# A change to a kernel

A Trainium2 kernel in raw Bass. Each change is traced through the code before it is run; then its result is given, and at the end why.

## The inputs

The reference program's inputs, by name, type and shape:

~~~text
x: float32 [1, 2048, 256]
ctx_1024: float32 [1, 1601, 256]
mask_BxSxS2_ik1: int32 [1, 2048, 1601]
L0_attn_wq: float32 [256, 256]
L0_attn_w_down: float32 [256, 128]
L0_attn_wk_up: float32 [128, 256]
L0_attn_wv_up: float32 [128, 256]
L0_attn_wo: float32 [256, 256]
L0_xattn_Wq: float32 [1024, 256]
L0_xattn_bq: float32 [1024]
L0_xattn_Wk: float32 [1024, 256]
L0_xattn_bk: float32 [1024]
L0_xattn_Wv: float32 [1024, 256]
L0_xattn_bv: float32 [1024]
L0_xattn_Wo: float32 [256, 1024]
L0_xattn_bo: float32 [256]
L0_ffn_weight: float32 [256, 256]
L0_ffn_ln_gamma: float32 [256]
L0_ffn_ln_beta: float32 [256]
~~~

## The kernel

This version passes the check below. Parts that the changes do not touch are left out, as marked.

~~~python
from contextlib import ExitStack
import concourse.bass as bass
from concourse import mybir
F32 = mybir.dt.float32
BF16 = mybir.dt.bfloat16
I32 = mybir.dt.int32
U32 = mybir.dt.uint32
ALU = mybir.AluOpType
ACT = mybir.ActivationFunctionType
AX_X = mybir.AxisListType.X
ReduceOp = bass.bass_isa.ReduceOp
P = 128
T, E = 2048, 256
EC = E // P
H, D = 16, 16
HALF = D // 2
TILES = T // P
BLK = 512
NB = T // BLK
TPB = BLK // P
PAGE = 64
G = 4
NG = H // G
VW = D + 1
LN_EPS = 1e-5
ATTN_SCALE = float(D) ** -0.5
NEG_BIG = -1e30
Q_PIECES = [0, 0, 0, 1, 1, 2]
K_PIECES = [0, 1, 2, 0, 1, 0]
TERM_ROWS = D * len(Q_PIECES)
SHIFT_ROWS = 2
STACK = TERM_ROWS + SHIFT_ROWS
# ... lines 33 to 40 left out
def banks(psum, first, n=1):
    return psum[:, first * BLK:(first + n) * BLK]
def project(nc, ctx, io, keep, psum):
    def sb(name, shape, dt=F32):
        return ctx.enter_context(nc.sbuf_tensor(name, shape, dt))
    def sem(name):
        return ctx.enter_context(nc.semaphore(name))
    x, ident, v_all = keep["x"], keep["ident"], keep["v_all"]
# ... lines 49 to 52 left out
    cos = sb("cos", [P, NB, BLK])
    sin = sb("sin", [P, NB, BLK])
# ... lines 55 to 61 left out
    xn_t = sb("xn_t", [P, EC, BLK])
    lat_t = sb("lat_t", [P, BLK])
    prod_a = sb("prod_a", [P, 4, BLK])
    prod_b = sb("prod_b", [P, 4, BLK])
    rot = sb("rot", [P, 4, BLK])
    rest = sb("rest", [P, 4, BLK])
    piece = [sb(f"piece{n}", [P, 4, BLK], BF16) for n in range(3)]
    x_bank = [banks(psum, 0), banks(psum, 1)]
    lat_bank = banks(psum, 2)
    v_bank = [banks(psum, 2), banks(psum, 3)]
    qk_bank = [[banks(psum, 4), banks(psum, 5)], [banks(psum, 6), banks(psum, 7)]]
# ... lines 73 to 76 left out
    const_ready = sem("const_ready")
# ... lines 78 to 95 left out
    with nc.Block() as block:
        @block.sync
        def _(sp):
# ... lines 99 to 103 left out
            with sp.Fori(0, NB) as tb:
                for n in range(3):
                    for u in range(4):
                        sp.wait_ge(piece_done[n], tb * 4 + u + 1)
                        dst = io["pieces"][u // 2, tb, n, u % 2].rearrange("f h t -> h f t")
                        sp.dma_start(dst, piece[n][:, u, :]).then_inc(piece_sent[n], 16)
            for n in range(3):
                sp.wait_ge(piece_sent[n], 16 * 4 * NB)
        @block.gpsimd
        def _(pool):
            nc.gpsimd.memset(ident[:, :], 0.0).then_inc(ident_ready, 1)
            nc.gpsimd.memset(minus_half[:, :], -0.5).then_inc(const_ready, 1)
            nc.gpsimd.memset(v_all[:, :, :, D:VW], 1.0).then_inc(const_ready, 1)
            nc.gpsimd.memset(keep["mask_row"][:, :], 0.0).then_inc(const_ready, 1)
            nc.gpsimd.memset(keep["ones"][:, :], 1.0).then_inc(const_ready, 1)
            pool.wait_ge(ident_ready, 1)
            nc.gpsimd.affine_select(out=ident[:, :], in_=ident[:, :], compare_op=ALU.not_equal, fill=1.0,
                                    base=0, pattern=[[-1, P]], channel_multiplier=1).then_inc(ident_ready, 1)
# ... lines 122 to 127 stand in the diff
                pool.wait_ge(var_done, tb + 1)
                nc.gpsimd.tensor_tensor(rstd[:, :], var[:, :], minus_half[:, :], ALU.pow).then_inc(rstd_done, 1)
            def rotate(tb):
                for u in range(4):
                    pool.wait_ge(prod_done, tb * 8 + 2 * u + 2)
                    pool.wait_ge(piece_done[0], tb * 4)
                    pool.wait_ge(rest_done, tb * 4)
                    op = ALU.add if u % 2 else ALU.subtract
                    nc.gpsimd.tensor_tensor(rot[:, u, :], prod_a[:, u, :], prod_b[:, u, :], op).then_inc(rot_done, 1)
                pool.wait_ge(piece_sent[2], tb * 64)
# ... lines 138 to 142 left out
            pool.wait_ge(const_ready, 6)
            norm(0)
            with pool.Fori(0, NB - 1) as tb:
# ... lines 146 to 149 left out
        def _(dve):
            def norm(tb):
# ... lines 152 to 155 left out
                dve.sem_inc(waits_met, 1)
# ... lines 157 to 160 left out
                for k in range(TPB):
                    nc.vector.tensor_scalar(xn[:, k, :], x[:, tb * TPB + k, :], mv[:, k, 0:1], rstd[:, k:k + 1],
                                            ALU.subtract, ALU.mult).then_inc(xn_ready, 1)
            def rotate(tb):
                dve.wait_ge(rot_done, tb * 4)
                for s in range(2):
                    dve.wait_ge(qk_ready, tb * 2 + s + 1)
                    even, odd = qk_bank[s]
                    for u, a, b in ((2 * s, cos, sin), (2 * s + 1, sin, cos)):
                        nc.vector.tensor_tensor(prod_a[:, u, :], even, a[:, tb, :], ALU.mult).then_inc(prod_done, 1)
                        nc.vector.tensor_tensor(prod_b[:, u, :], odd, b[:, tb, :], ALU.mult).then_inc(prod_done, 1)
# ... lines 172 to 179 left out
            with dve.Fori(0, NB - 1) as tb:
# ... lines 181 to 184 left out
        def _(act):
            for name, tile in (("cos", cos), ("sin", sin)):
                table = io[name].rearrange("f (b t) -> f (b t)", t=BLK)
                src = bass.AP(table.tensor, 0, [[0, H], [T, HALF], [1, T]])
                act.dma_start(tile[:, :, :].rearrange("p b t -> p (b t)"), src).then_inc(rope_loaded, 16)
            def project_copies(tb):
# ... lines 191 to 197 left out
                for k in range(2):
                    act.wait_ge(v_ready, tb * 2 + k + 1)
                    for n in range(2):
                        src = v_bank[k][:, n * E:(n + 1) * E].rearrange("p (h d) -> p h d", h=H)
                        nc.scalar.activation(v_all[:, tb * TPB + 2 * k + n, :, 0:D], src,
                                             ACT.Copy).then_inc(v_copied, 1)
            def cut(tb):
                for n, src, made in ((0, rot, rot_done), (1, rest, rest_done)):
                    act.wait_ge(piece_sent[n], tb * 64)
                    if n:
                        act.wait_ge(piece_done[2], tb * 4)
                    for u in range(4):
                        act.wait_ge(made, tb * 4 + u + 1)
                        nc.scalar.activation(piece[n][:, u, :], src[:, u, :], ACT.Copy).then_inc(piece_done[n], 1)
            act.wait_ge(const_ready, 3)
            project_copies(0)
            with act.Fori(0, NB - 1) as tb:
                project_copies(tb + 1)
                cut(tb)
            cut(NB - 1)
        @block.tensor
        def _(pe):
            pe.wait_ge(ident_ready, 2)
            pe.wait_ge(w_loaded, 64)
            with pe.Fori(0, NB) as tb:
                pe.wait_ge(xn_ready, tb * TPB + TPB)
                pe.wait_ge(xt_copied, tb * EC)
                for c in range(EC):
                    for k in range(TPB):
                        last = nc.tensor.transpose(x_bank[c][:, k * P:(k + 1) * P], xn[:, k, c * P:(c + 1) * P],
                                                   ident[:, :])
# ... lines 229 to 236 left out
                    last = nc.tensor.matmul(v_bank[k // 2][:, (k % 2) * E:(k % 2 + 1) * E],
                                            lat_t[:, k * P:(k + 1) * P], w_v[:, :], start=True, stop=True)
                    if k % 2:
                        last.then_inc(v_ready, 1)
                pe.wait_ge(prod_done, tb * 8)
                for n in range(2):
                    for c in range(EC):
                        last = nc.tensor.matmul(qk_bank[0][n], w_q[:, c, n::2], xn_t[:, c, :],
                                                start=c == 0, stop=c == EC - 1)
                last.then_inc(qk_ready, 1)
# ... lines 247 to 253 stand in the diff
    for r in range(TPB):
        keys = P * (r + 1)
        per = BLK // keys
        per = per if G % per == 0 else 1
        units += [[(h + n, r, b, keys, n * keys) for n in range(per)] for h in range(0, G, per)]
    return units
def attend(nc, ctx, io, keep, psum):
    def sb(name, shape, dt=F32):
        return ctx.enter_context(nc.sbuf_tensor(name, shape, dt))
    def sem(name):
        return ctx.enter_context(nc.semaphore(name))
    ident, v_all, attn = keep["ident"], keep["v_all"], keep["attn"]
    mask_row, ones = keep["mask_row"], keep["ones"]
    q_stack = sb("q_stack", [P, NB, H, BLK], BF16)
# ... lines 268 to 286 stand in the diff
    neg_max_done = sem("neg_max_done")
    shift_done = sem("shift_done")
# ... lines 289 to 304 stand in the diff
        stream += [("unit", k, n) for n in range(len(units[b]))]
        if k:
            stream.insert(len(stream) - len(units[b]) + TURN_LAG, ("turn", k - 1, 0))
    stream.append(("turn", len(order) - 1, 0))
    def cut(k):
        if k + 2 >= len(order):
# ... lines 311 to 333 stand in the diff
        for g in range(LOOPED, NG):
            body(b, g)
    with nc.Block() as block:
        @block.sync
        def _(sp):
            def load(b):
                d = [io["pieces"][s, b] for s in range(2)]
                row = H * BLK
                for n, rows in ((0, 3), (1, 2), (2, 1)):
                    at = sum(D * Q_PIECES.count(m) for m in range(n))
                    src = bass.AP(d[0].tensor, d[0].offset + n * D * row, [[0, rows], [row, D], [1, row]])
                    dst = q_stack[at:at + D * rows, b, :, :].rearrange("p h t -> p (h t)")
                    sp.dma_start(dst, src).then_inc(stack_loaded[b], 16)
                for at, rows in ((0, 3), (3, 2), (5, 1)):
                    src = bass.AP(d[1].tensor, d[1].offset, [[row, D * rows], [1, row]])
                    dst = k_stack[D * at:D * (at + rows), b, :, :].rearrange("p h t -> p (h t)")
                    sp.dma_start(dst, src).then_inc(stack_loaded[b], 16)
            def send_shift(b, g):
                sp.wait_ge(shift_done, index(b, g) * 2 + 2)
                for n in range(SHIFT_ROWS):
                    dst = q_stack[TERM_ROWS + n:TERM_ROWS + n + 1, b, bass.ds(g * G, G), :]
                    sp.dma_start(dst, shift[:, n, :]).then_inc(shift_sent, 16)
            load(0)
            for b in range(NB):
                if b + 1 < NB:
                    load(b + 1)
                with sp.Fori(0, NG) as g:
                    send_shift(b, g)
            sp.wait_ge(shift_sent, 16 * SHIFT_ROWS * NG * NB)
        @block.gpsimd
        def _(pool):
            one_bits = 0x3F803F80
# ... lines 366 to 397 stand in the diff
                            dve.wait_ge(neg_max_done, index(b, g))
                        unit = units[b][n]
                        h, r, c, keys, _ = unit[0]
                        m = len(unit)
                        src = bank[:, 0:m * keys].rearrange("p (m k) -> p m k", m=m)
                        nc.vector.tensor_reduce(part_max[:, h:h + m, r, c:c + 1], src, axis=AX_X,
                                                op=ALU.max).then_inc(m_read, 1)
                        if n == len(units[b]) - 1:
# ... lines 406 to 412 stand in the diff
                        dve.wait_ge(shift_done, index(b, g) * 2 + 1)
                        nc.vector.tensor_tensor(shift[:, 1, :], rows, shift[:, 0, :],
# ... lines 415 to 464 stand in the diff
                            last = nc.tensor.matmul(out, q_stack[0:TERM_ROWS, b, g * G + h, r * P:(r + 1) * P],
# ... lines 466 to 531 stand in the diff
    def sem(name):
        return ctx.enter_context(nc.semaphore(name))
    x, attn, ident = keep["x"], keep["attn"], keep["ident"]
    ctx_t, w_qk, bias_c, v_out = keep["ctx_t"], keep["w_qk"], keep["bias_c"], keep["v_out"]
    x2_t, row_fill, w_tern = keep["x2_t"], keep["row_fill"], keep["w_tern"]
    wo = sb("wo", [P, EC, E])
    cw_q = sb("cw_q", [P, HC, E + 1])
    cw_k = sb("cw_k", [P, HC, E])
    cw_v = sb("cw_v", [P, HC, E])
    cw_o = sb("cw_o", [P, HC, E])
    b_k = sb("b_k", [P, HC])
# ... lines 543 to 553 left out
    attn_t = sb("attn_t", [P, EC, BLK])
# ... lines 555 to 563 left out
    a_bank = [banks(psum, 0), banks(psum, 1)]
    y_bank = [banks(psum, 2), banks(psum, 3)]
    n_bank = [banks(psum, 4), banks(psum, 5)]
    w_bank = [banks(psum, 6), banks(psum, 7)]
# ... lines 568 to 595 left out
    V_FIRST = 7
    V_PAIRS = -(-S2_TILES // 2)
    N_W = V_FIRST + V_PAIRS
    with nc.Block() as block:
        @block.sync
        def _(sp):
# ... lines 602 to 610 left out
            sp.dma_start(b_o[:, :], bass.AP(io["bo"].tensor, 0, [[0, P], [1, E]])).then_inc(cross_w_loaded, 16)
# ... lines 612 to 614 left out
        def _(pool):
# ... lines 616 to 618 left out
            def stage(tb):
                pool.wait_ge(a_ready, tb * EC)
                nc.gpsimd.tensor_copy(attn_s[:, :, :], attn[:, bass.ds(tb * TPB, TPB), :]).then_inc(staged, 1)
            def norm(tb):
# ... lines 623 to 628 left out
                tiles = x[:, bass.ds(tb * TPB, TPB), :]
                bias = row_b[:, :].unsqueeze(1).to_broadcast([P, TPB, E])
                nc.gpsimd.tensor_tensor(tiles, tiles, bias, ALU.add).then_inc(bias_added, 1)
            stage(0)
            with pool.Fori(0, NB - 1) as tb:
                stage(tb + 1)
# ... lines 635 to 639 left out
        def _(dve):
# ... lines 641 to 646 left out
            def block_of_tiles(tb):
                for k in range(2):
                    dve.wait_ge(y_ready, tb * 2 + k + 1)
                    tiles = x[:, bass.ds(tb * TPB + 2 * k, 2), :]
# ... lines 651 to 653 left out
                dve.sem_inc(waits_met, 1)
# ... lines 655 to 658 left out
                dve.sem_inc(waits_met, 1)
# ... lines 660 to 663 left out
                for k in range(TPB):
                    nc.vector.tensor_scalar(xn[:, k, :], x[:, tb * TPB + k, :], mv[:, k, 0:1], rstd[:, k:k + 1],
                                            ALU.subtract, ALU.mult).then_inc(xn_ready, 1)
                for k in range(TPB):
                    dve.wait_ge(xn_ready, tb * TPB + k + 1)
                    dve.wait_ge(dot_done, tb * TPB + k)
                    nc.vector.tensor_tensor_reduce(out=dump[:, :], in0=xn[:, k, :], in1=row_w[:, 0:E], scale=1.0,
                                                   scalar=row_w[:, E:E + 1], op0=ALU.mult, op1=ALU.add,
                                                   accum_out=dots[:, k:k + 1]).then_inc(dot_done, 1)
                dve.wait_ge(dot_done, tb * TPB + TPB)
                nc.vector.tensor_scalar(row_fill[:, bass.ds(tb * TPB, TPB)], dots[:, :], -1.0, X_FILL,
                                        ALU.mult, ALU.add).then_inc(fill_done, 1)
            rows()
            dve.wait_ge(row_done, 2)
            with dve.Fori(0, NB) as tb:
# ... lines 679 to 683 left out
            nc.vector.tensor_scalar(keep["beta"][:, :], abs_all[:, :], 1.0 / (E * E), None, ALU.mult).then_inc(limit_done, 1)
            dve.wait_ge(limit_done, 1)
            nc.vector.tensor_scalar(limit[:, 0:1], keep["beta"][:, :], FFN_EPS, 0.5, ALU.add, ALU.mult).then_inc(limit_done, 1)
            nc.vector.tensor_scalar(limit[:, 1:2], keep["beta"][:, :], FFN_EPS, -0.5, ALU.add, ALU.mult).then_inc(limit_done, 1)
# ... lines 688 to 693 left out
        def _(act):
            def out(n, dst, src):
                act.wait_ge(w_ready, n + 1)
                nc.scalar.activation(dst, src, ACT.Copy).then_inc(w_copied, 1)
# ... lines 698 to 703 left out
            for n in range(V_PAIRS):
                src = w_bank[(V_FIRST + n) % 2]
                for m in range(2):
                    j = 2 * n + m
                    if j < S2_TILES:
                        rows = P if j < S2_TILES - 1 else S2_TAIL
                        act.wait_ge(w_ready, V_FIRST + n + 1)
                        done = nc.scalar.activation(v_out[0:rows, j, :], src[0:rows, m * E:(m + 1) * E], ACT.Copy)
                done.then_inc(w_copied, 1)
# ... lines 713 to 722 left out
            with act.Fori(0, NB - 1) as tb:
# ... lines 724 to 727 left out
        def _(pe):
# ... lines 729 to 741 left out
            for e in range(HC):
                last = nc.tensor.matmul(w_bank[0][:, 0:E + 1], b_k[:, e:e + 1].to_broadcast([P, P]), cw_q[:, e, :],
# ... lines 744 to 746 left out
            for e in range(HC):
                last = nc.tensor.matmul(w_bank[1][:, 0:E], b_v[:, e:e + 1].to_broadcast([P, P]), cw_o[:, e, :],
# ... lines 749 to 757 left out
            for n in range(V_PAIRS):
# ... lines 759 to 761 left out
                for j in range(2 * n, min(2 * n + 2, S2_TILES)):
                    keys = P if j < S2_TILES - 1 else S2_TAIL
                    dst = w_bank[(V_FIRST + n) % 2][0:keys, (j % 2) * E:(j % 2 + 1) * E]
                    for c in range(EC):
                        last = nc.tensor.matmul(dst, ctx_t[:, c, j * P:j * P + keys], w_vo[:, c, :],
# ... lines 767 to 769 left out
            def output(tb):
                pe.wait_ge(staged, tb + 1)
                pe.wait_ge(a_copied, tb * EC)
                for c in range(EC):
                    for k in range(TPB):
                        last = nc.tensor.transpose(a_bank[c][:, k * P:(k + 1) * P], attn_s[:, k, c * P:(c + 1) * P],
                                                   ident[:, :])
# ... lines 777 to 799 left out
def cross(nc, ctx, io, keep, psum):
    def sb(name, shape, dt=F32):
        return ctx.enter_context(nc.sbuf_tensor(name, shape, dt))
    def sem(name):
        return ctx.enter_context(nc.semaphore(name))
    x, ident = keep["x"], keep["ident"]
# ... lines 806 to 808 left out
    zeros = sb("zeros_s2", [P, S2])
# ... lines 810 to 813 left out
    rsum = sb("rsum_x", [P, 2])
# ... lines 815 to 825 left out
    scale = sb("scale3", [P, 1])
# ... lines 827 to 832 left out
    t_bank = [banks(psum, 4), banks(psum, 5)]
# ... lines 834 to 844 left out
    exp_done = sem("exp_done3")
    t_ready = sem("t_ready3")
# ... lines 847 to 849 left out
    rsum_done = sem("rsum_done3")
# ... lines 851 to 861 left out
    def pairs(engine, body, first=None):
# ... lines 863 to 867 left out
    with nc.Block() as block:
        @block.sync
        def _(sp):
            sp.dma_start(gamma[:, :], bass.AP(io["gamma"].tensor, 0, [[0, P], [1, E]])).then_inc(rows_loaded, 16)
            sp.dma_start(beta[:, :], bass.AP(io["beta"].tensor, 0, [[0, P], [1, E]])).then_inc(rows_loaded, 16)
# ... lines 873 to 880 left out
        def _(pool):
            nc.gpsimd.memset(zeros[:, :], 0.0).then_inc(set_done, 1)
# ... lines 883 to 885 left out
            def body(i, h, last):
                if not last:
                    pool.wait_ge(t_ready, i * NCH)
# ... lines 889 to 897 left out
                nc.gpsimd.tensor_tensor(rr[:, :], ra[:, :], ra[:, :], ALU.mult).then_inc(pool_step, 1)
                pool.wait_ge(pool_step, n + 3)
                nc.gpsimd.tensor_tensor(vb[:, :], rr[:, :], mv[:, 1:2], ALU.mult).then_inc(pool_step, 1)
# ... lines 901 to 905 left out
                nc.gpsimd.tensor_tensor(scale[:, :], ra[:, :], rb[:, :], ALU.mult).then_inc(pool_step, 1)
                pool.wait_ge(xn3_done, i)
                pool.wait_ge(z_done, i + 1)
                nc.gpsimd.tensor_tensor(zg[:, :], z[:, :], gamma[:, :], ALU.mult).then_inc(zg_done, 1)
                pool.wait_ge(zg_done, i + 1)
                nc.gpsimd.tensor_tensor(x3[:, bass.ds(i, 1), :].rearrange("p o e -> p (o e)"), zg[:, :], beta[:, :], ALU.add).then_inc(xn3_done, 1)
            pool.wait_ge(rows_loaded, 32)
            nc.gpsimd.tensor_tensor(e[:, 0, :], zeros[:, :], row_fill[:, 0:1].to_broadcast([P, S2]),
                                    ALU.add).then_inc(filled, 1)
            pool.wait_ge(filled, 1)
            pairs(pool, body)
        @block.vector
        def _(dve):
            def take(i, h):
# ... lines 920 to 922 left out
                dve.sem_inc(waits_met, 1)
# ... lines 924 to 927 left out
                nc.vector.tensor_scalar(neg[:, h:h + 1], neg[:, h:h + 1], -X_SCALE, None,
                                        ALU.mult).then_inc(max_done, 1)
            def body(i, h, last):
                for n, (j, m) in enumerate(CHUNKS):
                    if n % 2:
                        rows = P if n < NCH - 1 else S2_TAIL
                        dve.wait_ge(y_ready, i)
                        dve.wait_ge(t_ready, i * NCH + n + 1)
                        nc.vector.tensor_copy(p_t[0:rows, j:j + m, :].rearrange("p j q -> p (j q)"),
                                              t_bank[1][0:rows, 0:m * P]).then_inc(t_copied_v, 1)
                if not last:
                    take(i + 1, 1 - h)
                dve.wait_ge(exp_done, i + 1)
                nc.vector.reciprocal(rsum[:, h:h + 1], esum[:, h:h + 1]).then_inc(rsum_done, 1)
                dve.wait_ge(rsum_done, i + 1)
                dve.wait_ge(y_ready, i + 1)
                nc.vector.scalar_tensor_tensor(out=x[:, i, :], in0=y_bank[:, 0:E], scalar=rsum[:, h:h + 1],
                                               in1=x[:, i, :], op0=ALU.mult, op1=ALU.add).then_inc(x_added, 1)
                dve.wait_ge(x_added, i + 1)
                dve.sem_inc(waits_met, 1)
# ... lines 948 to 950 left out
                dve.sem_inc(waits_met, 1)
# ... lines 952 to 954 left out
                nc.vector.tensor_scalar(z[:, :], x[:, i, :], mv[:, 0:1], scale[:, :],
                                        ALU.subtract, ALU.mult).then_inc(z_done, 1)
                dve.wait_ge(xn3_done, i + 1)
                nc.vector.tensor_reduce(abs_max[:, bass.ds(i, 1)], x3[:, i, :], axis=AX_X, op=ALU.max,
                                        apply_absolute_value=True).then_inc(abs_done, 1)
            take(0, 0)
            pairs(dve, body)
        @block.scalar
        def _(act):
# ... lines 964 to 968 left out
            def exponential(i, h):
                act.wait_ge(max_done, 2 * i + 2)
                nc.scalar.activation(e[:, h, :], e[:, h, :], ACT.Exp, scale=X_SCALE, bias=neg[:, h:h + 1],
                                     accum_out=esum[:, h:h + 1]).then_inc(exp_done, 1)
            def body(i, h, last):
                if not last:
                    prepare(i + 1, 1 - h)
                for n, (j, m) in enumerate(CHUNKS):
                    if n % 2 == 0:
                        act.wait_ge(y_ready, i)
                        act.wait_ge(t_ready, i * NCH + n + 1)
                        nc.scalar.activation(p_t[:, j:j + m, :].rearrange("p j q -> p (j q)"),
                                             t_bank[0][:, 0:m * P], ACT.Copy).then_inc(t_copied_a, 1)
                if not last:
                    act.wait_ge(rsum_done, i)
# ... lines 984 to 986 left out
            pairs(act, body)
        @block.tensor
        def _(pe):
            def score(i, h):
                pe.wait_ge(qc_copied, i * EC)
                for c in range(EC):
                    for k in range(EC):
                        last = nc.tensor.matmul(q_bank[:, c * P:(c + 1) * P], w_qk[:, k, c * P:(c + 1) * P],
                                                x2_t[:, k, :, :].rearrange("p b t -> p (b t)")[:, bass.ds(i * P, P)],
# ... lines 996 to 999 left out
                for c0 in range(0, S2, BLK):
                    c1 = min(c0 + BLK, S2)
# ... lines 1002 to 1005 left out
            def body(i, h, last):
                if not last:
                    score(i + 1, 1 - h)
                pe.wait_ge(exp_done, i + 1)
                for n, (j0, m) in enumerate(CHUNKS):
# ... lines 1011 to 1015 left out
                    for j in range(j0, j0 + m):
                        keys = P if j < S2_TILES - 1 else S2_TAIL
                        last_t = nc.tensor.transpose(t_bank[n % 2][0:keys, (j - j0) * P:(j - j0 + 1) * P],
                                                     e[:, h, j * P:j * P + keys], ident[:, :])
                    last_t.then_inc(t_ready, 1)
                pe.wait_ge(x_added, i)
                for n, (j0, m) in enumerate(CHUNKS):
# ... lines 1023 to 1026 left out
                    for j in range(j0, j0 + m):
                        keys = P if j < S2_TILES - 1 else S2_TAIL
                        mm = nc.tensor.matmul(y_bank[:, 0:E], p_t[0:keys, j, :], v_out[0:keys, j, :],
# ... lines 1030 to 1032 left out
            pairs(pe, body)
def feed(nc, ctx, io, keep, psum):
    def sb(name, shape, dt=F32):
        return ctx.enter_context(nc.sbuf_tensor(name, shape, dt))
    def sem(name):
        return ctx.enter_context(nc.semaphore(name))
    x, x3, ident, w_tern = keep["x"], keep["x3"], keep["ident"], keep["w_tern"]
# ... lines 1040 to 1046 left out
    xq_t = sb("xq_t", [P, EC, BLK])
    y = sb("y", [P, 2, TPB, E])
    x_bank = [banks(psum, 0), banks(psum, 1)]
    y_bank = [banks(psum, 2), banks(psum, 3)]
# ... lines 1051 to 1060 left out
    with nc.Block() as block:
        @block.sync
        def _(sp):
# ... lines 1064 to 1070 left out
        def _(pool):
# ... lines 1072 to 1074 left out
        def _(dve):
            nc.vector.tensor_reduce(top[:, :], keep["abs_max"][:, :], axis=AX_X, op=ALU.max).then_inc(top_done, 1)
            dve.wait_ge(top_everywhere, 1)
            nc.vector.reciprocal(to_q[:, :], top_all[:, :]).then_inc(factor_done, 1)
            nc.vector.tensor_tensor(back_1[:, :], top_all[:, :], keep["beta"][:, :], ALU.mult).then_inc(factor_done, 1)
            dve.wait_ge(factor_done, 2)
            nc.vector.tensor_scalar(to_q[:, :], to_q[:, :], QB, None, ALU.mult).then_inc(factor_done, 1)
            nc.vector.tensor_scalar(back[:, :], back_1[:, :], 1.0 / QB, None, ALU.mult).then_inc(factor_done, 1)
# ... lines 1083 to 1088 left out
            def add(tb):
                if tb >= 2:
                    dve.wait_ge(y_sent[tb % 2], tb // 2 * 16)
                for k in range(TPB):
                    dve.wait_ge(y_ready, tb * 2 + k // 2 + 1)
                    nc.vector.scalar_tensor_tensor(out=y[:, tb % 2, k, :], in0=y_bank[k // 2][:, (k % 2) * E:(k % 2 + 1) * E],
                                                   scalar=back[:, :], in1=x[:, tb * TPB + k, :],
                                                   op0=ALU.mult, op1=ALU.add).then_inc(y_added, 1)
# ... lines 1097 to 1102 left out
        def _(act):
            act.wait_ge(factor_done, 4)
            for tb in range(NB):
                act.wait_ge(xq_done, tb)
                nc.scalar.activation(scaled[:, :, :], x3[:, tb * TPB:(tb + 1) * TPB, :], ACT.Copy,
                                     scale=to_q[:, :]).then_inc(scaled_done, 1)
# ... lines 1109 to 1113 left out
        def _(pe):
            for tb in range(NB):
                pe.wait_ge(xq_done, tb + 1)
                pe.wait_ge(xt_copied, tb * EC)
                for c in range(EC):
                    for k in range(TPB):
                        last = nc.tensor.transpose(x_bank[c][:, k * P:(k + 1) * P], xq[:, k, c * P:(c + 1) * P],
                                                   ident[:, :])
# ... lines 1122 to 1131 left out
def build(nc, io):
    with ExitStack() as outer:
        def sb(name, shape, dt=F32):
            return outer.enter_context(nc.sbuf_tensor(name, shape, dt))
        psum = outer.enter_context(nc.psum_tensor("psum", [P, 8 * BLK], F32))
        keep = {"x": sb("x_sb", [P, TILES, E]), "ident": sb("ident", [P, P])}
        with ExitStack() as own:
            def sbo(name, shape, dt=F32):
                return own.enter_context(nc.sbuf_tensor(name, shape, dt))
            keep["attn"] = sbo("attn", [P, TILES, E])
            with ExitStack() as early:
# ... lines 1143 to 1149 stand in the diff
                with ExitStack() as ctx:
                    attend(nc, ctx, io, keep, psum)
            keep["x2_t"] = sbo("x2_t", [P, EC, NB, BLK])
            keep["row_fill"] = sbo("row_fill", [P, TILES])
            keep["ctx_t"] = sbo("ctx_t", [P, EC, S2])
            keep["w_qk"] = sbo("w_qk", [P, EC, E])
            keep["bias_c"] = sbo("bias_c", [P, EC])
            keep["v_out"] = sbo("v_out", [P, S2_TILES, E])
            keep["w_tern"] = sbo("w_tern", [P, EC, E])
            keep["beta"] = sbo("beta", [P, 1])
            keep["abs_max"] = sbo("abs_max", [P, TILES])
            with ExitStack() as ctx:
                fold(nc, ctx, io, keep, psum)
            keep["x3"] = keep["attn"]
            with ExitStack() as ctx:
                cross(nc, ctx, io, keep, psum)
            with ExitStack() as ctx:
                feed(nc, ctx, io, keep, psum)
def rope_tables():
    import numpy as np
    inv = 1.0 / 10000.0 ** (np.arange(0, D, 2, dtype=np.float32) / D)
# ... lines 1171 to 1173 left out
def kernel(x, ctx_1024, mask_BxSxS2_ik1, L0_attn_wq, L0_attn_w_down, L0_attn_wk_up, L0_attn_wv_up, L0_attn_wo,
# ... lines 1175 to 1190 left out
    io = {name: nc.dram_tensor("in_" + name, a.shape, mybir.dt.from_np(a.dtype), kind="ExternalInput").ap()
          for name, a in arrays.items()}
    io["pieces"] = nc.dram_tensor("pieces", (2, NB, 3, 2, HALF, H, BLK), BF16, kind="Internal").ap()
    io["out"] = nc.dram_tensor("out", (T, E), F32, kind="ExternalOutput").ap()
# ... lines 1195 to 1197 left out
~~~

## The check

Each version is built for the chip and then run in the instruction-level simulator with its race detector on. The run must end, and the outputs must be finite and agree with the reference within bounds. A version can fail by a data race, a semaphore race, a deadlock, NaN or inf, wrong values, a read of memory that it has not written, or a refusal by the build. The simulator fills memory that was never written with NaN and refuses most reads of bytes that still belong to an earlier tile.

## Change 1, to the kernel above

~~~diff
--- before.py
+++ after.py
@@ -122,6 +122,7 @@
             nc.gpsimd.memset(eps[:, :], LN_EPS).then_inc(const_ready, 1)
             pool.wait_ge(const_ready, 5)
             nc.gpsimd.memset(keep["mask_row"][0:1, 0:PAGE], NEG_BIG).then_inc(const_ready, 1)
+            nc.gpsimd.memset(keep["mask_row"][0:1, P:P + PAGE], NEG_BIG).then_inc(const_ready, 1)
             def norm(tb):
                 pool.wait_ge(mv_done, tb * TPB + TPB)
                 nc.gpsimd.tensor_tensor(var[:, :], mv[:, :, 1], eps[:, :], ALU.add).then_inc(var_done, 1)
@@ -247,7 +248,7 @@
                 for n in range(2):
                     last = nc.tensor.matmul(qk_bank[1][n], w_k[:, n::2], lat_t[:, :], start=True, stop=True)
                 last.then_inc(qk_ready, 1)
-TURN_LAG = 2
+TURN_LAG = 3
 AHEAD = [(10, 10), (8, 10), (12, 10), (18, 10)]
 def max_units(b):
     units = [[(h, r, c, BLK, 0)] for c in range(b) for r in range(TPB) for h in range(G)]
@@ -268,19 +269,16 @@
     k_stack = sb("k_stack", [P, NB, H, BLK], BF16)
     v_group = sb("v_group", [P, TILES, G, VW])
     probs = sb("probs", [P, 2, G, BLK])
-    zeros = sb("zeros", [P, PAGE])
     out_t = sb("out_t", [P, NG, BLK])
     part_max = sb("part_max", [P, G, TPB, NB])
     neg_max = sb("neg_max", [P, G * TPB])
     shift = sb("shift", [G * TPB, SHIFT_ROWS, P], BF16)
-    rsum = sb("rsum", [P, NG, TPB, G])
+    rsum = sb("rsum", [P, TPB, G])
     s_bank = [banks(psum, h) for h in range(G)]
-    m_bank = [banks(psum, 4), banks(psum, 5)]
-    o_bank = banks(psum, 6)
-    t_bank = [banks(psum, n) for n in (7, 4, 5, 6)]
+    o_bank = banks(psum, 4)
+    m_bank = [banks(psum, n) for n in (5, 6, 7)]
     stack_loaded = [sem(f"stack_loaded{b}") for b in range(NB)]
     one_rows_set = sem("one_rows_set")
-    zeros_set = sem("zeros_set")
     o_cleared = sem("o_cleared")
     m_ready = sem("m_ready")
     m_read = sem("m_read")
@@ -289,16 +287,14 @@
     shift_sent = sem("shift_sent")
     s_ready = sem("s_ready")
     exp_done = sem("exp_done")
-    hidden = sem("hidden")
     v_staged = sem("v_staged")
     pv_done = sem("pv_done")
     o_copied = sem("o_copied")
-    t_ready = sem("t_ready")
+    o_turned = sem("o_turned")
     rsum_done = sem("rsum_done")
-    attn_done = sem("attn_done")
+    out_done = sem("out_done")
     units = [max_units(b) for b in range(NB)]
     steps = [TPB * (b + 1) for b in range(NB)]
-    per_m = [len(u) + 1 for u in units]
     order = [(b, g) for b in range(NB) for g in range(NG)]
     stream = []
     for k, (b, _) in enumerate(order):
@@ -311,23 +307,43 @@
             return len(stream)
         b, g = order[k + 2]
         return stream.index(("unit", k + 2, 0)) + AHEAD[b][min(g, 1)] + 1
-    def m_part(b, g):
+    parts = [stream[:cut(-1)]]
+    for k, (b, g) in enumerate(order):
+        part = stream[cut(k - 1):cut(k)]
+        done = {NG - 2: [k - 2, k - 1] + ([k - 3] if b else []), NG - 1: [k - 1]}.get(g, [])
+        for n, kk in enumerate(sorted(done)):
+            part.insert(len(part) * (n + 2) // (len(done) + 2), ("out", kk, 0))
+        parts.append(part)
+    parts.append([("out", len(order) - 1, 0)])
+    starts = [sum(len(p) for p in parts[:n]) for n in range(len(parts))]
+    part_banks = [[1 if n == len(p) - 1 and n % 3 == 0 else n % 3 for n in range(len(p))] for p in parts]
+    bank_of = sum(part_banks, [])
+    def since(n, at):
+        at += starts[n]
+        return next((d for d in range(1, at + 1) if bank_of[at - d] == bank_of[at]), None)
+    LOOPED = NG - 2
+    def entries_of(b, g):
         static = isinstance(g, int)
         k = b * NG + (g if static else 0)
-        first, last = cut(k - 1) if k >= 0 else 0, cut(k)
-        for at in range(first, last):
-            what, kk, n = stream[at]
+        for at, (what, kk, n) in enumerate(parts[k + 1]):
             if static:
-                yield what, *order[kk], n, at, m_bank[at % 2]
+                yield what, *order[kk], n, starts[k + 1] + at, since(k + 1, at), m_bank[part_banks[k + 1][at]]
             else:
-                yield what, b, g + (kk - b * NG), n, g * per_m[b] + at, m_bank[at % 2]
+                nearest = min(since(k + 1 + i, at) for i in range(LOOPED))
+                yield (what, b, g + (kk - k), n, g * len(parts[k + 1]) + (starts[k + 1] + at), nearest,
+                       m_bank[part_banks[k + 1][at]])
     def s_base(b, g):
         return g * steps[b] + NG * sum(steps[:b])
     def index(b, g):
         return g + NG * b
     def first_col(b, s):
         return max(0, s - TPB * b) * P
-    LOOPED = NG - 2
+    def following(b, g):
+        if not isinstance(g, int) or g + 1 < NG:
+            return b, g + 1
+        return (b + 1, 0) if b + 1 < NB else None
+    def chunks_before(b, g):
+        return g * (b + 1) + NG * sum(range(b + 1))
     def groups(engine, b, body):
         with engine.Fori(0, LOOPED) as g:
             body(b, g)
@@ -366,32 +382,29 @@
             def set_ones(b):
                 rows = k_stack[TERM_ROWS:STACK, b, :, :].rearrange("p h t -> p (h t)").bitcast(U32)
                 nc.gpsimd.memset(rows, one_bits).then_inc(one_rows_set, 1)
-            def group(b, g):
-                pool.wait_ge(one_rows_set, min(b + 2, NB))
-                pool.wait_ge(pv_done, s_base(b, g))
-                nc.gpsimd.tensor_copy(v_group[:, 0:steps[b], :, :],
-                                      v_all[:, 0:steps[b], bass.ds(g * G, G), :]).then_inc(v_staged, 1)
-                for s in range(TPB * b, steps[b]):
-                    pool.wait_ge(v_staged, index(b, g) + 1)
-                    pool.wait_ge(exp_done, (s_base(b, g) + s + 1) * G)
-                    col = first_col(b, s)
-                    zero = zeros[PAGE:P, :].unsqueeze(1).to_broadcast([P - PAGE, G, PAGE])
-                    nc.gpsimd.tensor_tensor(probs[PAGE:P, s % 2, :, col:col + PAGE], zero, zero,
-                                            ALU.mult).then_inc(hidden, 1)
-            nc.gpsimd.memset(zeros[:, :], 0.0).then_inc(zeros_set, 1)
-            pool.wait_ge(zeros_set, 1)
+            def stage(b, g, c):
+                nc.gpsimd.tensor_copy(v_group[:, c * TPB:(c + 1) * TPB, :, :],
+                                      v_all[:, c * TPB:(c + 1) * TPB, bass.ds(g * G, G), :]).then_inc(v_staged, 1)
             set_ones(0)
             for b in range(NB):
                 if b + 1 < NB:
-                    pool.wait_ge(hidden, NG * TPB * b)
+                    if b:
+                        pool.wait_ge(v_staged, chunks_before(b, 0))
                     set_ones(b + 1)
-                with pool.Fori(0, NG) as g:
-                    group(b, g)
+                pool.wait_ge(one_rows_set, min(b + 2, NB))
+                for c in range(b + 1):
+                    if 0 < b and c < b:
+                        pool.wait_ge(pv_done, s_base(b, 0) - steps[b - 1] + (c + 1) * TPB)
+                    stage(b, 0, c)
+                with pool.Fori(1, NG) as g:
+                    for c in range(b + 1):
+                        pool.wait_ge(pv_done, s_base(b, g) + ((c + 1) * TPB - steps[b]))
+                        stage(b, g, c)
         @block.vector
         def _(dve):
             nc.vector.memset(o_bank, 0.0).then_inc(o_cleared, 1)
             def maxima(entries):
-                for what, b, g, n, at, bank in entries:
+                for what, b, g, n, at, _, bank in entries:
                     dve.wait_ge(m_ready, at + 1)
                     if what == "unit":
                         if n == 0:
@@ -406,7 +419,7 @@
                             dve.wait_ge(m_read, at + 1)
                             nc.vector.tensor_reduce(neg_max[:, :], part_max[:, :, :, 0:b + 1], axis=AX_X, op=ALU.max,
                                                     negate=True).then_inc(neg_max_done, 1)
-                    else:
+                    elif what == "turn":
                         dve.wait_ge(shift_sent, index(b, g) * 16 * SHIFT_ROWS)
                         rows = bank[0:G * TPB, 0:P]
                         nc.vector.tensor_copy(shift[:, 0, :], rows).then_inc(shift_done, 1)
@@ -415,50 +428,52 @@
                                                 ALU.subtract).then_inc(shift_done, 1)
                         dve.wait_ge(shift_done, index(b, g) * 2 + 2)
                         dve.sem_inc(m_read, 1)
-            maxima(m_part(0, -1))
+                    else:
+                        if index(b, g):
+                            dve.wait_ge(out_done, index(b, g))
+                        view = bank.rearrange("p (r h w) -> p r h w", r=TPB, h=G)
+                        nc.vector.reciprocal(rsum[:, :, :], view[:, :, :, D]).then_inc(rsum_done, 1)
+                        dve.wait_ge(rsum_done, index(b, g) + 1)
+                        dst = attn[:, TPB * b:TPB * (b + 1), g * G * D:(g + 1) * G * D]
+                        nc.vector.tensor_tensor(dst.rearrange("p r (h d) -> p r h d", h=G), view[:, :, :, 0:D],
+                                                rsum[:, :, :].unsqueeze(3).to_broadcast([P, TPB, G, D]),
+                                                ALU.mult).then_inc(out_done, 1)
+                        dve.wait_ge(out_done, index(b, g) + 1)
+                        dve.sem_inc(m_read, 1)
+            maxima(entries_of(0, -1))
             for b in range(NB):
-                groups(dve, b, lambda b, g: maxima(m_part(b, g)))
-                for g in range(NG):
-                    dve.wait_ge(t_ready, index(b, g) + 1)
-                    view = t_bank[g].rearrange("p (r h w) -> p r h w", r=TPB, h=G)
-                    if b:
-                        dve.wait_ge(attn_done, NG * b)
-                    nc.vector.reciprocal(rsum[:, g, :, :], view[:, :, :, D]).then_inc(rsum_done, 1)
-                for g in range(NG):
-                    dve.wait_ge(rsum_done, index(b, g) + 1)
-                    view = t_bank[g].rearrange("p (r h w) -> p r h w", r=TPB, h=G)
-                    dst = attn[:, TPB * b:TPB * (b + 1), g * G * D:(g + 1) * G * D]
-                    nc.vector.tensor_tensor(dst.rearrange("p r (h d) -> p r h d", h=G), view[:, :, :, 0:D],
-                                            rsum[:, g, :, :].unsqueeze(3).to_broadcast([P, TPB, G, D]),
-                                            ALU.mult).then_inc(attn_done, 1)
+                groups(dve, b, lambda b, g: maxima(entries_of(b, g)))
+            maxima(entries_of(NB, 0))
         @block.scalar
         def _(act):
+            def step(b, g, s):
+                n = s_base(b, g) + s
+                col = first_col(b, s)
+                if not isinstance(n, int) or n >= 2:
+                    act.wait_ge(pv_done, n - 1)
+                for h in range(G):
+                    act.wait_ge(s_ready, n * G + h + 1)
+                    nc.scalar.activation(probs[:, s % 2, h, col:BLK], s_bank[h][:, col:BLK], ACT.Exp,
+                                         scale=ATTN_SCALE).then_inc(exp_done, 1)
             def group(b, g):
-                for s in range(steps[b]):
-                    n = s_base(b, g) + s
-                    col = first_col(b, s)
-                    if s >= 2:
-                        act.wait_ge(pv_done, n - 1)
-                    for h in range(G):
-                        act.wait_ge(s_ready, n * G + h + 1)
-                        nc.scalar.activation(probs[:, s % 2, h, col:BLK], s_bank[h][:, col:BLK], ACT.Exp,
-                                             scale=ATTN_SCALE).then_inc(exp_done, 1)
+                for s in range(1, steps[b]):
+                    step(b, g, s)
+                if following(b, g):
+                    step(*following(b, g), 0)
                 act.wait_ge(pv_done, s_base(b, g) + steps[b])
-                act.wait_ge(t_ready, NG * b)
+                if b:
+                    act.wait_ge(o_turned, index(b, g) - NG + 1)
                 nc.scalar.activation(out_t[:, g, :], o_bank, ACT.Copy).then_inc(o_copied, 1)
+            step(0, 0, 0)
             for b in range(NB):
-                with act.Fori(0, NG) as g:
-                    group(b, g)
+                groups(act, b, group)
         @block.tensor
         def _(pe):
             def maxima(entries):
-                for what, b, g, n, at, bank in entries:
-                    if not isinstance(at, int) or at >= 2:
-                        pe.wait_ge(m_read, at - 1)
-                    if what == "turn":
-                        pe.wait_ge(neg_max_done, index(b, g) + 1)
-                        last = nc.tensor.transpose(bank[0:G * TPB, 0:P], neg_max[:, :], ident[:, :])
-                    else:
+                for what, b, g, n, at, since_last, bank in entries:
+                    if since_last is not None:
+                        pe.wait_ge(m_read, at + (1 - since_last))
+                    if what == "unit":
                         for h, r, c, keys, col in units[b][n]:
                             out = bank[:, col:col + keys]
                             diagonal = c == b
@@ -466,66 +481,79 @@
                                                     k_stack[0:TERM_ROWS, c, g * G + h, 0:keys],
                                                     start=True, stop=not diagonal)
                             if diagonal:
-                                last = nc.tensor.matmul(out[:, keys - PAGE:keys], mask_row[0:TERM_ROWS, :],
+                                last = nc.tensor.matmul(out[:, keys - PAGE:keys], mask_row[0:TERM_ROWS, 0:P],
                                                         ones[0:TERM_ROWS, :], start=False, stop=True)
-                    last.then_inc(m_ready, 1)
+                        last.then_inc(m_ready, 1)
+                    elif what == "turn":
+                        pe.wait_ge(neg_max_done, index(b, g) + 1)
+                        nc.tensor.transpose(bank[0:G * TPB, 0:P], neg_max[:, :], ident[:, :]).then_inc(m_ready, 1)
+                    else:
+                        pe.wait_ge(o_copied, index(b, g) + 1)
+                        for r in range(TPB):
+                            last = nc.tensor.transpose(bank[:, r * P:(r + 1) * P], out_t[:, g, r * P:(r + 1) * P],
+                                                       ident[:, :])
+                        last.then_inc(m_ready, 1)
+                        pe.wait_ge(m_ready, at + 1)
+                        pe.sem_inc(o_turned, 1)
             def scores(b, g, s, h):
+                n = s_base(b, g) + s
                 col = first_col(b, s)
-                if s:
-                    pe.wait_ge(exp_done, (s_base(b, g) + s - 1) * G + h + 1)
-                nc.tensor.matmul(s_bank[h][:, col:BLK],
-                                 k_stack[0:STACK, s // TPB, g * G + h, (s % TPB) * P:(s % TPB + 1) * P],
-                                 q_stack[0:STACK, b, g * G + h, col:BLK], start=True, stop=True)\
-                    .then_inc(s_ready, 1)
+                if not isinstance(n, int) or n:
+                    pe.wait_ge(exp_done, (n - 1) * G + h + 1)
+                diagonal = s >= TPB * b
+                last = nc.tensor.matmul(s_bank[h][:, col:BLK],
+                                        k_stack[0:STACK, s // TPB, g * G + h, (s % TPB) * P:(s % TPB + 1) * P],
+                                        q_stack[0:STACK, b, g * G + h, col:BLK], start=True, stop=not diagonal)
+                if diagonal:
+                    last = nc.tensor.matmul(s_bank[h][:, col:col + PAGE], mask_row[0:TERM_ROWS, PAGE:P + PAGE],
+                                            ones[0:TERM_ROWS, :], start=False, stop=True)
+                last.then_inc(s_ready, 1)
             def weigh(b, g, s):
                 n = s_base(b, g) + s
                 col = first_col(b, s)
                 pe.wait_ge(exp_done, n * G + G)
-                if s >= TPB * b:
-                    pe.wait_ge(hidden, index(b, g) * TPB + s - TPB * b + 1)
+                if s % TPB == 0:
+                    pe.wait_ge(v_staged, chunks_before(b, g) + s // TPB + 1)
                 if s == 0:
-                    pe.wait_ge(v_staged, index(b, g) + 1)
                     pe.wait_ge(o_copied, index(b, g))
-                    pe.wait_ge(attn_done, NG * b)
                 for h in range(G):
                     last = nc.tensor.matmul(o_bank[32 * h:32 * h + VW, col:BLK], v_group[:, s, h, :],
                                             probs[:, s % 2, h, col:BLK], start=s == 0, stop=s == steps[b] - 1)
                 last.then_inc(pv_done, 1)
             def group(b, g):
-                entries = list(m_part(b, g))
-                weights = [BLK - first_col(b, s) for s in range(steps[b])]
+                entries = list(entries_of(b, g))
+                pairs = [((b, g), s) for s in range(1, steps[b])]
+                if following(b, g):
+                    pairs.append((following(b, g), 0))
+                weights = [BLK - first_col(where[0], s) for where, s in pairs]
                 done = 0
-                if entries and b:
-                    pe.wait_ge(attn_done, NG * b)
-                pe.wait_ge(shift_sent, (index(b, g) + 1) * 16 * SHIFT_ROWS)
-                for s in range(steps[b]):
+                for i, (where, s) in enumerate(pairs):
+                    if s == 0:
+                        pe.wait_ge(shift_sent, (index(*where) + 1) * 16 * SHIFT_ROWS)
                     for h in range(G):
-                        scores(b, g, s, h)
-                        due = len(entries) * (sum(weights[:s]) + weights[s] * (h + 1) / (G + 1)) // sum(weights)
+                        scores(*where, s, h)
+                        due = len(entries) * (sum(weights[:i]) + weights[i] * (h + 1) / (G + 1)) // sum(weights)
                         maxima(entries[done:int(due)])
                         done = int(due)
-                    if s:
-                        weigh(b, g, s - 1)
-                    due = len(entries) * sum(weights[:s + 1]) // sum(weights)
+                    weigh(b, g, s - 1 if s else steps[b] - 1)
+                    due = len(entries) * sum(weights[:i + 1]) // sum(weights)
                     maxima(entries[done:due])
                     done = due
-                weigh(b, g, steps[b] - 1)
+                if not following(b, g):
+                    weigh(b, g, steps[b] - 1)
             pe.wait_ge(o_cleared, 1)
             pe.wait_ge(stack_loaded[0], 96)
-            maxima(m_part(0, -1))
+            maxima(entries_of(0, -1))
+            pe.wait_ge(one_rows_set, 1)
+            pe.wait_ge(shift_sent, 16 * SHIFT_ROWS)
+            for h in range(G):
+                scores(0, 0, 0, h)
             for b in range(NB):
-                pe.wait_ge(one_rows_set, b + 1)
                 if b + 1 < NB:
+                    pe.wait_ge(one_rows_set, b + 2)
                     pe.wait_ge(stack_loaded[b + 1], 96)
                 groups(pe, b, group)
-                for g in range(NG):
-                    pe.wait_ge(o_copied, index(b, g) + 1)
-                    if g:
-                        pe.wait_ge(m_read, cut(index(b, NG - 1)))
-                    for r in range(TPB):
-                        last = nc.tensor.transpose(t_bank[g][:, r * P:(r + 1) * P], out_t[:, g, r * P:(r + 1) * P],
-                                                   ident[:, :])
-                    last.then_inc(t_ready, 1)
+            maxima(entries_of(NB, 0))
 def fold(nc, ctx, io, keep, psum):
     def sb(name, shape, dt=F32):
         return ctx.enter_context(nc.sbuf_tensor(name, shape, dt))
@@ -1143,7 +1171,7 @@
                 def sbe(name, shape, dt=F32):
                     return early.enter_context(nc.sbuf_tensor(name, shape, dt))
                 keep["v_all"] = sbe("v_all", [P, TILES, H, VW])
-                keep["mask_row"] = sbe("mask_row", [P, P], BF16)
+                keep["mask_row"] = sbe("mask_row", [P, P + PAGE], BF16)
                 keep["ones"] = sbe("ones", [P, PAGE], BF16)
                 with ExitStack() as ctx:
                     project(nc, ctx, io, keep, psum)
~~~

### Trace

1. Hunks in order.
- Pool writes `mask_row[0:1, P:P + PAGE]`; `const_ready` gains an increment.
- `TURN_LAG` goes from 2 to 3; `AHEAD` stays.
- `zeros`, `hidden`, `t_ready` and `attn_done` go. `rsum` loses its group axis. `o_bank` is bank 4, `m_bank` is banks 5 to 7. `o_turned` and `out_done` are new.
- `parts`, `starts`, `part_banks`, `since` and `entries_of` replace `m_part`; "out" entries join the stream.
- Pool stages `v_group` by chunks and no longer zeroes probabilities.
- DVE handles "out" entries through `m_bank`.
- ACT and PE run step 0 of the following group inside the current group; the diagonal mask becomes a matmul.
- `mask_row` grows to `[P, P + PAGE]`.

2. Constants. Both row-0 memsets follow `pool.wait_ge(const_ready, 5)`, so the full zero fill precedes them. The total becomes 7 while Pool later waits for 6. Does that wait protect a `mask_row` reader? The value 6 releases `norm(0)`, which uses `eps` and `minus_half`, both complete by 5. `mask_row` is read only in `attend`, in a later Block. Nothing printed waits for the seventh increment itself; the Block end, whose code is not shown, stands between it and the readers.

3. Mask operand. `mask_row[0:TERM_ROWS, PAGE:P + PAGE]` holds zeros in columns 64 to 127 and -1e30 in row 0 of columns 128 to 191. As the stationary operand it gives key partitions 0 to 63 a zero and 64 to 127 -1e30, for queries `col:col + PAGE`. That is the rectangle the old zero writes covered. The first matmul has `start=True` over `col:BLK` and the second `start=False` inside it. The Trainium skill's PSUM page says a matmul without `first_mm` adds where the bit is set, so the mask adds. `s_ready` rises once per head, on the last matmul.

4. Stream positions. `max_units(b)` gives 16b + (1 + 2 + 4 + 4) units: 11, 27, 43, 59. Block k of the stream starts at S0=0, S1=11, S2=23, S3=35, S4=47, S5=75, since each block after the first also holds a turn. Turn k-1 stands at Sk + 3: turn 1 at 26, turn 2 at 38, turn 3 at 50, turn 4 at 78.
Cuts: cut(-1) = 11+11 = 22, cut(0) = 34, cut(1) = 46, cut(2) = 47+8+1 = 56, cut(3) = 75+10+1 = 86.

5. Parts for b = 0. `parts[1]` is 22..33 and `parts[2]` is 34..45, 12 entries each, with the turn at index 4. `parts[3]` is 46..55 with outs 0 and 1 put in at 5 and 8: 12 entries, turn 3 at index 4. `parts[4]` is 56..85, 30 entries, with out 2 inserted at 30*2//3 = 20: 31 entries, turn 4 at 78-56 = 22, moved to 23. The two looped parts have equal lengths in every block (12, 28, 44, 60), so `g * len(parts[k + 1])` counts correctly.

6. Banks and `since`. Within a part, banks run 0, 1, 2; a last entry that would use bank 0 uses bank 1. The wait `m_read >= at + 1 - since_last` is exactly the count after the previous user of that bank. In the loop the smaller distance is taken, which waits at least as long. The last two parts both use bank 1 with distance 1, so PE waits for the previous read. This closes.

7. Steps and banks in ACT and PE. Every `steps[b]` is a multiple of 4, so slot `s % 2` keeps alternating across groups; `act.wait_ge(pv_done, n - 1)` frees slot n-2. PE waits for `exp_done` up to `(n - 1) * G + h + 1` before rewriting `s_bank[h]`. `weigh` at s=0 waits for `o_copied`, so `o_bank` is copied before its next first matmul. In Pool, for b=0 and g=1, `pv_done` must reach 4, the whole previous group, before `v_group` chunk 0 is rewritten. For b=1, chunk 0 waits for 16 - 4 + 4 = 16. These close.

8. "out" on DVE and PE. PE waits for `o_copied` of that group, transposes into an `m_bank`, and raises `o_turned` only after `m_ready` covers the transposes. DVE waits for `out_done` before raising `m_read`, so PE cannot reuse the bank during the read. `out_t` has all 128 rows defined because DVE clears `o_bank` first.

9. The moved wait. The old group began with `pe.wait_ge(shift_sent, (index(b, g) + 1) * 16 * SHIFT_ROWS)`. Now group k carries this wait for group k+1, at its last pair:
`if s == 0: pe.wait_ge(shift_sent, (index(*where) + 1) * 16 * SHIFT_ROWS)`.
Has PE issued turn k+1 by then? That turn lies in `parts[k + 1]`, so its index must be below the entries already issued.
For b=0 the weights are 384, 256, 128 for s = 1, 2, 3 and 512 for the following s=0: total 1280, of which 768 precede the last pair.
- k=0, 1, 2: 12*768//1280 = 7 entries issued; turn at index 4. Passed.
- k=3: `following(0, 3)` is `(1, 0)`. 31*768//1280 = 18 entries issued, indices 0 to 17; turn 4 is at index 23.

10. Following k=3. PE reaches i=3 with done=18 and waits for `shift_sent >= (4 + 1) * 32 = 160`. SP's `send_shift` adds 32 per group after `shift_done` reaches `index * 2 + 2`. DVE raises `shift_done` for index 4 only in turn 4, after `dve.wait_ge(m_ready, at + 1)`. The transpose that raises this `m_ready` is in PE's own `entries[18:]`, called only after the wait. Turns 0 to 3 give 4*32 = 128, so 160 never arrives. ACT then waits for `s_ready` of step n=16, DVE for the next `m_ready`, SP for `shift_done` 10.

11. Could something else issue turn 4 earlier? PE issues entries only through `maxima`, in order. The call after i=2 has `due = len(entries) * sum(weights[:3]) // sum(weights)` = 18. The group is static (g=3 is in `range(LOOPED, NG)`), so the numbers are fixed in Python. No schedule changes them.

12. Other block boundary. k=7: 43 entries, turn 8 at 206-172 = 34, moved to 35 by out 6 at 28. Weights before the last pair are 2816 of 3328: 43*2816//3328 = 36, so index 35 is just issued. The fault at k=3 is met well before this.

13. Weighing. The mask, the bank rotation and the `probs` and `v_group` reuse close. The wait in step 9 comes ahead of the turn it depends on in PE's own program, at the end of the first block, on every schedule. The seventh `const_ready` increment of step 2 is at most a possibility. The forecast is a hang with PE waiting on `shift_sent` for 160 while it stays at 128.

Verdict before the run: it deadlocks (chance of passing: 4 in 100).

### Result

The version deadlocked.

~~~text
DeadlockException: Deadlock detected!
simulate(): machine quiescent with 14 timeline(s) still parked — deadlock:
  Core 0: PE waits for SP, SP waits for DVE, DVE waits for PE.
  The program has branches, so an instruction said to be still to come may never run.
  Core 0: PE is stuck at I-4870 (EventSemaphore, just before kernel.py:504): shift_sent (Sem137) is 128 and must be >= 160. SP I-687 (DMACopy, kernel.py:371) would add 16, but comes 1 instruction after I-11519, where SP is stuck; 5 more instructions would add to it.
  Co
~~~

## Trying a fix

Steps 9 and 10 found it: PE parks on `shift_sent` 128 against 160 with turn 4 unissued. The slip recurs at k=14: turn 15 is index 52 of 53, 49 issued. The repair must issue every turn before its wait; `TURN_LAG` 2 leaves turn 4 at index 22.

~~~diff
--- before.py
+++ after.py
@@ -526,5 +526,5 @@
                 if following(b, g):
                     pairs.append((following(b, g), 0))
-                weights = [BLK - first_col(where[0], s) for where, s in pairs]
+                weights = [BLK - first_col(where[0], s) if s else 0 for where, s in pairs]
                 done = 0
                 for i, (where, s) in enumerate(pairs):
~~~

With weight 0 on the following group's step 0, `due` reaches `len(entries)` after the preceding pair, so the wait comes after the whole part, turn included, at k=3 and k=14 alike. The last pair keeps `due` at that length, so nothing is issued twice. Earlier "out" entries wait only for `o_copied` of finished groups. No buffer or count changes. The main risk is an unrelated fault that the early hang hid in later blocks. Chance of passing: 88 in 100.

The patched version passed the check.

The run confirms that issuing the whole part ahead of the wait ends the hang at k=3, and later blocks passed too; the patched version was not run on a chip. The fault is cured, with more order than needed: entries behind the turn also precede the wait, so none of them stands among the last pair's matmuls any more, even in groups whose turn was already issued in time. In the forecast, "wait only for `o_copied`" is false: PE also waits for `m_read` there.

## Why change 1 failed

The rule comes from the code: PE runs its program in order, so a wait must come after every PE instruction that its count needs. Before the change, the wait stood at the start of a group, after the whole preceding group's `m_part`, which held the turn needed. A chip would hang too: the order is PE's own program, and the Trainium skill's page on debugging hangs lists unsatisfiable semaphore waits as a cause.

The trace in hindsight. The trace's forecast was right, and steps 9 and 10 decided it. The trace is incomplete: step 12 tested k=7 but not k=14. There `parts[15]` has 50+3 = 53 entries, and 53*6912//7424 = 49 are issued before the wait, short of index 52. That second hang was never reached in a run of its own; the weight of 0 removes it by the same line. The seventh `const_ready` increment of step 2 remains in the patched version; its pass settles that for the simulator only.

To carry over. When a wait moves ahead of work that the same in-order engine issues, check for every group that all the work its count needs stands before it. Where a formula spreads that work, compare the issued count with the needed entry's index in each group whose part differs, not only at block boundaries.
